# A change to a kernel

A Trainium2 kernel in raw Bass. Each change is traced through the code before it is run; then its result is given, and at the end why.

## The inputs

From the reference program:

~~~python
kernel_name = 'mk_flamingo_gated_d1_seqx_r8_055a3b'
~~~

The reference program's inputs, by name, type and shape:

~~~text
x: float32 [4, 256, 256]
ctx_2048: float32 [4, 256, 256]
g_xattn: float32 [1]
g_ffn: float32 [1]
L0_xattn_ln_w: float32 [256]
L0_xattn_ln_b: float32 [256]
L0_xattn_wq: float32 [2048, 256]
L0_xattn_wq_scale: float32 []
L0_xattn_q_in_scale: float32 [256]
L0_xattn_wqx: float32 [2048, 256]
L0_xattn_wqx_scale: float32 []
L0_xattn_qx_in_scale: float32 [256]
L0_xattn_wk: float32 [1024, 256]
L0_xattn_wk_scale: float32 []
L0_xattn_k_in_scale: float32 [256]
L0_xattn_wv: float32 [1024, 256]
L0_xattn_wv_scale: float32 []
L0_xattn_v_in_scale: float32 [256]
L0_xattn_w_kv_x: float32 [2048, 256]
L0_xattn_qln_w: float32 [128]
L0_xattn_qln_b: float32 [128]
L0_xattn_kln_w: float32 [128]
L0_xattn_kln_b: float32 [128]
L0_xattn_qxln_w: float32 [128]
L0_xattn_qxln_b: float32 [128]
L0_xattn_kxln_w: float32 [128]
L0_xattn_kxln_b: float32 [128]
L0_xattn_wproj: float32 [256, 4096]
L0_xattn_proj_w_scale: float32 []
L0_xattn_proj_in_scale: float32 []
L0_xattn_proj_smooth: float32 [4096]
L0_ffn_w_gate: float32 [256, 8]
L0_ffn_w1: float32 [8, 256, 512]
L0_ffn_w3: float32 [8, 256, 512]
L0_ffn_w2: float32 [8, 512, 256]
~~~

## The kernel

This version passes the check below. Parts that the changes do not touch are left out, as marked.

~~~python
from contextlib import ExitStack
import concourse.bass as bass
from concourse import mybir
P = 128
F32, F32R = mybir.dt.float32, mybir.dt.float32r
BF16, F16, I16 = mybir.dt.bfloat16, mybir.dt.float16, mybir.dt.int16
ALU = mybir.AluOpType
ACT = mybir.ActivationFunctionType
AX = mybir.AxisListType.X
EPS = 1e-5
FP8_MAX = 448.0
GRID = 2.0 ** -8
CLIP = FP8_MAX * GRID
ROUND7 = 1.5 * 2.0 ** 23 * 2.0 ** 7
WHOLE = 1.5 * 2.0 ** 23
C_LNW, C_LNB, C_INS, C_HLN, C_SMOOTH, C_SCAL = 0, 2, 4, 12, 20, 52
N_COLS = 60
S_WQ, S_WQX, S_WK, S_WV, S_PROJ, S_PIN, S_GX, S_GF = range(8)
def attention(nc, x, ctxT, wT, wkvT, wpT, cols, eye, acc, attn_gate, ident, col, half, spare, row_norm):
    B, S, H = x.shape
    T = B * S
    NT = T // P
    KT = H // P
    ST = S // P
    D = P
    G = 8
    BLK = 8 * D
    NC_C = 6
    HC = 2 * S
    es = ExitStack()
    with es:
        def sb(name, shape, dt=F32):
            return es.enter_context(nc.sbuf_tensor(name, shape, dt))
        def sem(name):
            return es.enter_context(nc.semaphore(name))
        def bank(name):
            return es.enter_context(nc.psum_tensor(name, [P, 512], F32))
# ... lines 38 to 46 left out
        QN = 2 * ST * NC_C * D
# ... lines 48 to 50 left out
        ctx_lo = sb("ctx_lo", [P, KT, T], F32R)
        w_raw = spare[:].rearrange("p (k c) -> p k c", k=KT)
        x1 = spare[:].rearrange("p (t h) -> p t h", t=NT)
        x1_stat6 = sb("x1_stat6", [P, NT, 6])
        x1_mv = sb("x1_mv", [P, NT, 2])
        x1_rstd = sb("x1_rstd", [P, NT])
        w_sum = sb("w_sum", [P, KT, NC_C])
        w_scale = sb("w_scale", [P, KT, 8])
        w_mean = sb("w_mean", [P, KT, NC_C])
        w_ring = sb("w_ring", [P, 2, 2, KT, BLK], F32R)
        wp_raw = sb("wp_raw", [P, 4, H])
# ... lines 62 to 76 left out
        probs = shared[:, 0:2 * 2 * S].rearrange("p (s t) -> p s t", s=2)
        pt_hi = sb("pt_hi", [P, ST * 2, S], F32R)
        pt_lo = sb("pt_lo", [P, ST * 2, S], F32R)
        y_bf = sb("y_bf", [P, 2, 2 * S], BF16)
        y16 = sb("y16", [P, 2, 2 * S], F16)
        cq = sb("cq", [P, 2, 2, 2 * S], F32R)
        gate = sb("gate", [P, 4])
        pj_a, pj_b = bank("pj_a"), bank("pj_b")
        s_bank = [bank("s_0"), bank("s_1")]
        t_bank = [bank("t_0"), bank("t_1")]
        o_bank, acc_bank = bank("o_bank"), bank("acc_bank")
        cols_loaded = sem("cols_loaded")
        x_loaded = [sem(f"x_loaded_{c}") for c in range(3)]
        ctx_loaded = [sem(f"ctx_loaded_{c}") for c in range(3)]
        w_loaded, wp_loaded = sem("w_loaded"), sem("wp_loaded")
        consts_ready, ln_stats, ln_chain, ln_rstd = sem("consts_ready"), sem("ln_stats"), sem("ln_chain"), sem("ln_rstd")
        z_ready, zt_done = sem("z_ready"), sem("zt_done")
        xq_y, xq_clip, xq_grid, xq_ready = sem("xq_y"), sem("xq_clip"), sem("xq_grid"), sem("xq_ready")
        ln_shift_part, ln_shift = sem("ln_shift_part"), sem("ln_shift")
        ctx_hi_done, ctx_split = sem("ctx_hi_done"), sem("ctx_split")
        w_summed, w_centred = sem("w_summed"), sem("w_centred")
        w_hi_done, w_ready = sem("w_hi_done"), sem("w_ready")
        wp_hi_done, wp_ready = sem("wp_hi_done"), sem("wp_ready")
        pj_done, stats_ready, var_eps, rstd_ready, normq_done, normkv_done = (
            sem("pj_done"), sem("stats_ready"), sem("var_eps"), sem("rstd_ready"),
            sem("normq_done"), sem("normkv_done"))
        tq_done, aff_done, qhi_done, khi_done, ksplit_done, qsplit_done, xsplit_done = (
            sem("tq_done"), sem("aff_done"), sem("qhi_done"), sem("khi_done"), sem("ksplit_done"),
            sem("qsplit_done"), sem("xsplit_done"))
        scores_done, max_done, exp_done, rsum_ready, probs_ready = (
            sem("scores_done"), sem("max_done"), sem("exp_done"), sem("rsum_ready"), sem("probs_ready"))
        pt_done, pthi_done, ptlo_done = sem("pt_done"), sem("pthi_done"), sem("ptlo_done")
        pv_done, o_read, clip_done, grid_done, cq_done = (
            sem("pv_done"), sem("o_read"), sem("clip_done"), sem("grid_done"), sem("cq_done"))
        out_done, acc_read = sem("out_done"), sem("acc_read")
        gated, x_reloaded, x1_ready = sem("gated"), sem("x_reloaded"), sem("x1_ready")
        x1_stats, x1_mean, x1_eps, x1_rstd_ready = sem("x1_stats"), sem("x1_mean"), sem("x1_eps"), sem("x1_rstd_ready")
        act_gate, w_meaned, w_scales_ready = sem("act_gate"), sem("w_meaned"), sem("w_scales_ready")
        ones_set, inverted = sem("ones_set"), sem("inverted")
        pool_gate, sync_gate, var_eps0 = sem("pool_gate"), sem("sync_gate"), sem("var_eps0")
        W_DMAS = 6
        U = B * G
# ... lines 119 to 122 left out
        def input_tile(n):
            c = min(n // 8, 2)
            i, w = n - 8 * c, (chunks[c][1] - chunks[c][0]) * P
            typ, k = (i // KT, i % KT) if c < 2 else (i % 4, i // 4)
            if c < 2:
                src = t_bank[c][:, k * w:(k + 1) * w]
                y, y_int = (homes[c].bitcast(d)[:, i * w:(i + 1) * w] for d in (BF16, F16))
            else:
                src = t_bank[k][:]
                home = (y_bf, y16)[i % 2]
                y, y_int = (home[:, i // 2 % 2, :].bitcast(d) for d in (BF16, F16))
            to = xq[:, typ, k, chunks[c][0] * P:chunks[c][1] * P]
            return c, typ * KT + k, src, y, y_int, to
        def above(value, least):
            return not isinstance(value, int) or value > least
        def below(unit):
            return not isinstance(unit, int) or unit < U
        def later(g, par, b, by):
            n = b + by
            return (g + n // B, (par + n // B) % 2, n % B)
        block = es.enter_context(nc.Block())
        def steps(step):
            for u in range(1, U):
                step(u // B, u // B % 2, u % B)
        @block.sync
        def _(sp):
# ... lines 149 to 151 left out
            def load_w(g):
                for blk, src, at, n in ((0, wq_v, g * 2 * D, 2), (2, wq_v, g * 2 * D + 2 * G * D, 2),
                                        (4, wq_v, g * D + 4 * G * D, 1), (7, wq_v, g * D + 5 * G * D, 1),
                                        (5, wkv_v, g * D, 1), (6, wkv_v, g * D + G * D, 1)):
                    sp.dma_start(w_raw[:, :, blk * D:(blk + n) * D],
                                 src[:, :, bass.ds(at, n * D)]).then_inc(w_loaded, 16)
            def load_wp(g):
                for a in range(2):
                    sp.dma_start(wp_raw[:, 2 * a:2 * a + 2, :],
                                 wp_v[:, bass.ds(g * 2 + a * 2 * G, 2), :]).then_inc(wp_loaded, 16)
            def load_x(c):
                t = slice(*chunks[c])
                sp.dma_start(acc[:, t], x.rearrange("b (s p) h -> p (b s) h", p=P)[:, t]).then_inc(x_loaded[c], 16)
            def load_ctx(c):
                t = slice(chunks[c][0] * P, chunks[c][1] * P)
                sp.dma_start(ctx_raw[:, :, t], ctxT.rearrange("(k p) t -> p k t", p=P)[:, :, t]).then_inc(ctx_loaded[c], 16)
# ... lines 168 to 187 left out
        def _(pe):
            def project_q(v, par, b, st, to=pj_a, free=None):
                n = 2 * v + st if free is None else free
                t0 = (b * ST + st) * P
                if above(n, 0):
                    pe.wait_ge(normq_done, n)
                for typ, c0 in ((0, 0), (1, 2 * D)):
                    for i, (k, part) in enumerate(((0, 0), (0, 1), (1, 0), (1, 1))):
                        m = pe.matmul(to[:, c0:c0 + 2 * D], xq[:, typ, k, t0:t0 + P],
                                      w_ring[:, par, part, k, c0:c0 + 2 * D], start=i == 0, stop=i == 3)
                m.then_inc(pj_done, 1)
            def project_kv(v, par, b, st, to=pj_b, free=None):
                n = 2 * v + st if free is None else free
                t0 = (b * ST + st) * P
                if above(n, 0):
# ... lines 203 to 212 left out
            def scores(u, b, a, st):
                f = 4 * u + 2 * a + st
                if st == 0 and a == 0:
                    pe.wait_ge(ksplit_done, u + 1)
                    pe.wait_ge(qsplit_done, u + 1)
                if st == 0 and a == 1:
                    pe.wait_ge(xsplit_done, u + 1)
                if above(f, 1):
# ... lines 221 to 228 left out
            def turn_probs(u, a, st):
                f = 4 * u + 2 * a + st
                pe.wait_ge(probs_ready, f + 1)
                if above(f, 0):
                    pe.wait_ge(ptlo_done, f)
                for kt in range(ST):
                    for h in range(2):
                        c = (kt * 2 + h) * P
                        m = pe.transpose(pt_bank[:, c:c + P], probs[:, st, h * S + kt * P:h * S + (kt + 1) * P], ident[:])
                m.then_inc(pt_done, 1)
            def turn_heads(u, b, i, to=hd_bank):
                if i < 2:
                    pe.wait_ge((normq_done, normkv_done)[i], 2 * u + 2)
                if u > 0:
                    pe.wait_ge(aff_done, 3 * u + i)
                for j, blk in enumerate(((0, 1), (4, 5), (2, 3))[i]):
                    for st in range(ST):
                        c = (j * ST + st) * P
                        m = pe.transpose(to[:, c:c + P], qn[:, b % 2, st, blk * D:(blk + 1) * D], ident[:])
                m.then_inc(tq_done, 1)
# ... lines 249 to 276 left out
            def turn_input(c):
                pe.wait_ge(z_ready, c + 1)
                if c == 2:
                    pe.wait_ge(xq_y, 16)
                for k in range(KT):
                    for j, t in enumerate(range(*chunks[c])):
                        to = t_bank[c][:, (k * 2 + j) * P:(k * 2 + j + 1) * P] if c < 2 else t_bank[k][:, j * P:(j + 1) * P]
                        m = pe.transpose(to, acc[:, t, k * P:(k + 1) * P], ident[:])
                m.then_inc(zt_done, 1)
# ... lines 286 to 324 left out
            def step(g, par, b):
                u = 4 * g + b
                gv, pv, bv = later(g, par, b, 2)
                bh = later(g, par, b, 1)[2]
                g1, p1, b1 = later(g, par, b, -1)
                g2, p2, b2 = later(g, par, b, -2)
                if above(u, 0):
                    turn_probs(u - 1, 1, 0)
                scores(u, b, 0, 0)
                scores(u, b, 0, 1)
                if below(u + 1):
                    turn_heads(u + 1, bh, 0)
                if below(u + 2):
                    if bv == 0:
                        pe.wait_ge(w_ready, gv + 1)
                    project_q(u + 2, pv, bv, 0)
                if above(u, 0):
                    turn_probs(u - 1, 1, 1)
                if below(u + 2):
                    project_kv(u + 2, pv, bv, 0)
                if above(u, 1):
                    out_project(g2, p2, b2, u - 2, 1)
                if above(u, 0):
                    values(u - 1, b1, 1)
                turn_probs(u, 0, 0)
                if below(u + 1):
                    turn_heads(u + 1, bh, 1)
                scores(u, b, 1, 0)
                scores(u, b, 1, 1)
                turn_probs(u, 0, 1)
                if below(u + 2):
                    project_q(u + 2, pv, bv, 1)
                    project_kv(u + 2, pv, bv, 1)
                values(u, b, 0)
                if above(u, 0):
                    out_project(g1, p1, b1, u - 1, 0)
                if below(u + 1):
                    turn_heads(u + 1, bh, 2)
# ... lines 363 to 370 left out
        def _(act):
            def square_q(v, st, src=pj_a):
                act.wait_ge(pj_done, 2 * (2 * v + st) + 1)
                for j in range(4):
                    act.activation(sq_junk[:, j, :], src[:, j * D:(j + 1) * D], ACT.Square, scale=float(D) ** -0.5,
                                   accum_out=ssq[:, st, j:j + 1])
            def square_kv(v, b, st, src=pj_b):
                act.wait_ge(pj_done, 2 * (2 * v + st) + 2)
                for j in range(2):
                    act.activation(sq_junk[:, 4 + j, :], src[:, j * D:(j + 1) * D], ACT.Square, scale=float(D) ** -0.5,
                                   accum_out=ssq[:, st, 4 + j:5 + j])
                if st == 0 and above(v, B - 1):
                    act.wait_ge(pv_done, 2 * v - 2 * B + 2)
                act.copy(v_hi[:, b, st, :], src[:, 2 * D:4 * D]).then_inc(stats_ready, 1)
            def exps(u, a, st):
                f = 4 * u + 2 * a + st
                act.wait_ge(max_done, f + 1)
                if above(f, 1):
                    act.wait_ge(pt_done, f - 1)
                for h in range(2):
                    e = act.activation(probs[:, st, h * S:(h + 1) * S], s_bank[st][:, h * S:(h + 1) * S], ACT.Exp,
                                       bias=nmax[:, st, h:h + 1], accum_out=psumm[:, st, h:h + 1])
                e.then_inc(exp_done, 1)
            def probs_hi(u, a, st):
                act.wait_ge(pt_done, 4 * u + 2 * a + st + 1)
                act.copy(pt_hi[:, :, st * P:(st + 1) * P],
                         pt_bank[:].rearrange("p (n s) -> p n s", n=4)).then_inc(pthi_done, 1)
            def affine(u, i, src=hd_bank):
                act.wait_ge(tq_done, 3 * u + i + 1)
                at = (0, 2 * HC, HC)[i]
                for w, c0, n in (((0, 0, HC),), ((2, 0, S), (3, S, S)), ((1, 0, HC),))[i]:
                    m = act.activation(qk[:, at + c0:at + c0 + n], src[:, c0:c0 + n], ACT.Identity,
                                       scale=head_w[:, 2 * w:2 * w + 1], bias=head_w[:, 2 * w + 1:2 * w + 2])
                m.then_inc(aff_done, 1)
            def smooth(g, u, a):
                n = 2 * u + a
                act.wait_ge(pv_done, n + 1)
                if not isinstance(n, int):
                    act.sem_inc(act_gate, 1)
                if above(n, 1):
                    act.wait_ge(clip_done, n - 1)
                    if not isinstance(n, int):
                        act.sem_inc(act_gate, 1)
                for h in range(2):
                    m = act.activation(y_bf[:, a, h * S:(h + 1) * S], o_bank[:, h * S:(h + 1) * S], ACT.Copy,
                                       scale=inv_smooth[:, bass.ds(g * 2 + a * 16 + h, 1)])
                m.then_inc(o_read, 1)
            def weights_hi(g, par, c):
                act.wait_ge(w_centred, 2 * g + (1 - c // 2 if g == 0 else c // 2) + 1)
                if c == 0 and g > 1:
                    act.wait_ge(pj_done, 16 * (g - 1))
                k, c0 = c // 2, (c % 2) * BLK // 2
                act.copy(w_ring[:, par, 0, k, c0:c0 + BLK // 2], w_raw[:, k, c0:c0 + BLK // 2]).then_inc(w_hi_done, 1)
            act.wait_ge(cols_loaded, 32)
            act.activation(gate[:, 0:1], col[:, C_SCAL + S_GX:C_SCAL + S_GX + 1], ACT.Tanh).then_inc(gated, 1)
            def affine_in(n):
                c, col_i, src, to, _, _ = input_tile(n)
                act.wait_ge(zt_done, c + 1)
                if n >= 20:
                    act.wait_ge(xq_ready, n - 3)
                act.activation(to, src, ACT.Identity, scale=in_scale[:, col_i:col_i + 1],
                               bias=in_shift[:, col_i:col_i + 1]).then_inc(xq_y, 1)
            def split_ctx(c):
                act.wait_ge(ctx_loaded[c], 16)
                t = slice(chunks[c][0] * P, chunks[c][1] * P)
                act.copy(ctx_hi[:, :, t], ctx_raw[:, :, t]).then_inc(ctx_hi_done, 1)
            def square(n):
                v, st = n // ST, n % ST
                if n >= 1:
                    act.wait_ge(stats_ready, n)
                if n >= 2:
                    act.wait_ge(rstd_ready, n - 1)
                square_q(v, st, early_banks[n][0])
                square_kv(v, v, st, early_banks[n][1])
# ... lines 445 to 485 left out
            def prepare(g, b, place):
                if g + 1 < G and b < 2:
                    c = 2 * b + place if g > 0 else (b - 1) * 9 + 2 * place
                    for n in ((c,) if g > 0 else (c, c + 1)):
                        if 0 <= n < 4:
                            weights_hi(g + 1, (g + 1) % 2, n)
            def step(g, par, b):
                u = 4 * g + b
                bv = (b + 2) % B
                g1 = later(g, par, b, -1)[0]
                affine(u, 2)
                if above(u, 0):
                    probs_hi(u - 1, 1, 0)
                prepare(g, b, 0)
                if below(u + 1):
                    affine(u + 1, 0)
                if above(u, 0):
                    exps(u, 0, 0)
                    probs_hi(u - 1, 1, 1)
                if below(u + 2):
                    square_q(u + 2, 0)
                    square_kv(u + 2, bv, 0)
                if above(u, 0):
                    exps(u, 0, 1)
                prepare(g, b, 1)
                if above(u, 0):
                    smooth(g1, u - 1, 1)
                probs_hi(u, 0, 0)
                if below(u + 1):
                    affine(u + 1, 1)
                probs_hi(u, 0, 1)
                exps(u, 1, 0)
                if below(u + 2):
                    square_q(u + 2, 1)
                    square_kv(u + 2, bv, 1)
                exps(u, 1, 1)
                smooth(g, u, 0)
# ... lines 523 to 527 left out
        def _(dve):
            def head_bc(r, n):
                return r.rearrange("p (n o) -> p n o", o=1).broadcast_to([P, n, D])
            def normalise_q(v, b, st, src=pj_a):
                dve.wait_ge(rstd_ready, 2 * v + st + 1)
                dve.tensor_tensor(qn[:, b % 2, st, 0:4 * D].rearrange("p (n d) -> p n d", d=D),
                                  src[:].rearrange("p (n d) -> p n d", d=D), head_bc(rstd[:, st, 0:4], 4),
                                  ALU.mult).then_inc(normq_done, 1)
            def normalise_kv(v, b, st, src=pj_b):
                dve.wait_ge(rstd_ready, 2 * v + st + 1)
                dve.tensor_tensor(qn[:, b % 2, st, 4 * D:6 * D].rearrange("p (n d) -> p n d", d=D),
                                  src[:, 0:2 * D].rearrange("p (n d) -> p n d", d=D),
                                  head_bc(rstd[:, st, 4:6], 2), ALU.mult)
                dve.tensor_tensor(v_lo[:, b, st, :], src[:, 2 * D:4 * D], v_hi[:, b, st, :].bitcast(F32),
                                  ALU.subtract).then_inc(normkv_done, 1)
            def split_heads(u, b, i):
                c = slice(*((0, HC), (2 * HC, 3 * HC), (HC, 2 * HC))[i])
                if i == 1:
                    dve.wait_ge(aff_done, 3 * u + 2)
                    dve.tensor_copy(qk_hi[:, b % 2, c], qk[:, c]).then_inc(khi_done, 1)
                    dve.wait_ge(khi_done, u + 1)
                else:
                    dve.wait_ge(qhi_done, 2 * u + 1 + i // 2)
                dve.tensor_tensor(qk_lo[:, b % 2, c], qk[:, c], qk_hi[:, b % 2, c].bitcast(F32),
                                  ALU.subtract).then_inc((qsplit_done, ksplit_done, xsplit_done)[i], 1)
            def row_max(u, a, st):
                dve.wait_ge(scores_done, 4 * u + 2 * a + st + 1)
                dve.tensor_reduce(nmax[:, st, :], s_bank[st][:].rearrange("p (h t) -> p h t", h=2), AX, ALU.max,
                                  negate=True).then_inc(max_done, 1)
            def row_sum(u, a, st):
                dve.wait_ge(exp_done, 4 * u + 2 * a + st + 1)
                dve.reciprocal(rsum[:, st, :], psumm[:, st, :]).then_inc(rsum_ready, 1)
            def probs_lo(u, a, st):
                dve.wait_ge(pthi_done, 4 * u + 2 * a + st + 1)
                c = slice(st * P, (st + 1) * P)
                dve.tensor_tensor(pt_lo[:, :, c], pt_bank[:].rearrange("p (n s) -> p n s", n=4),
                                  pt_hi[:, :, c].bitcast(F32), ALU.subtract).then_inc(ptlo_done, 1)
            def quantise(u, a):
                n = 2 * u + a
                if above(n, 1):
                    dve.wait_ge(cq_done, n - 1)
                dve.wait_ge(o_read, n + 1)
                dve.tensor_scalar(y16[:, a, :], y_bf[:, a, :], -CLIP, CLIP, ALU.max, ALU.min).then_inc(clip_done, 1)
                dve.wait_ge(clip_done, n + 1)
                dve.tensor_scalar(y16[:, a, :].bitcast(I16), y16[:, a, :].bitcast(I16), ROUND7, -ROUND7,
                                  ALU.add, ALU.add).then_inc(grid_done, 1)
            def accumulate(u, b):
                dve.wait_ge(out_done, u + 1)
                a = acc[:, b * ST:(b + 1) * ST, :].rearrange("p s h -> p (s h)")
                if u < B:
                    dve.tensor_copy(a, acc_bank[:]).then_inc(acc_read, 1)
                else:
                    dve.tensor_tensor(a, acc_bank[:], a, ALU.add).then_inc(acc_read, 1)
            def x1_tiles(b):
                tiles = range(b * ST, (b + 1) * ST)
# ... lines 583 to 585 left out
                for t in tiles:
                    dve.scalar_tensor_tensor(x1[:, t, :], acc[:, t, :], attn_gate[:, 0:1], x1[:, t, :],
                                             ALU.mult, ALU.add).then_inc(x1_ready, 1)
                for t in tiles:
                    dve.wait_ge(x1_ready, t + 1)
# ... lines 591 to 594 left out
            def x1_normalise(b):
                dve.wait_ge(x1_rstd_ready, b + 1)
                for t in range(b * ST, (b + 1) * ST):
                    dve.tensor_scalar(acc[:, t, :], x1[:, t, :], x1_mv[:, t, 0:1], x1_rstd[:, t:t + 1],
                                      ALU.subtract, ALU.mult).then_inc(row_norm, 1)
            def sum_weights(g, k):
                dve.wait_ge(w_loaded, 16 * W_DMAS * (g + 1))
                dve.tensor_reduce(w_sum[:, k], w_raw[:, k, 0:NC_C * D].rearrange("p (n d) -> p n d", d=D), AX,
                                  ALU.add).then_inc(w_summed, 1)
                dve.wait_ge(w_summed, KT * g + (1 - k if g == 0 else k) + 1)
                dve.tensor_scalar(w_mean[:, k], w_sum[:, k], -1.0 / D, None, ALU.mult).then_inc(w_meaned, 1)
            def centre_weights(g, k, blocks):
                dve.wait_ge(w_meaned, KT * g + (1 - k if g == 0 else k) + 1)
                for n in blocks:
                    w = w_raw[:, k, n * D:(n + 1) * D]
                    if n < NC_C:
                        m = dve.tensor_scalar(w, w, w_mean[:, k, n:n + 1], w_scale[:, k, n:n + 1], ALU.add, ALU.mult)
                    else:
                        m = dve.tensor_scalar(w, w, w_scale[:, k, n:n + 1], None, ALU.mult)
                if n == 7:
                    m.then_inc(w_centred, 1)
            def weights_lo(g, par, c):
                dve.wait_ge(w_hi_done, 4 * g + ((c + 2) % 4 if g == 0 else c) + 1)
                k, c0 = c // 2, (c % 2) * BLK // 2
                m = dve.tensor_tensor(w_ring[:, par, 1, k, c0:c0 + BLK // 2], w_raw[:, k, c0:c0 + BLK // 2],
                                      w_ring[:, par, 0, k, c0:c0 + BLK // 2].bitcast(F32), ALU.subtract)
                if c == (1 if g == 0 else 3):
                    m.then_inc(w_ready, 1)
            def row_stats(c):
                tiles = range(*chunks[c])
                dve.wait_ge(x_loaded[c], 16)
                for t in tiles:
                    dve.bn_stats(stat6[:, t, :], acc[:, t, :]).then_inc(ln_chain, 1)
                dve.wait_ge(ln_chain, tiles[-1] + 1)
                for t in tiles:
                    m = dve.bn_aggr(mv[:, t, :], stat6[:, t, :])
                m.then_inc(ln_stats, 1)
            def row_normalise(c):
                dve.wait_ge(ln_rstd, c + 1)
                for t in range(*chunks[c]):
                    m = dve.tensor_scalar(acc[:, t, :], acc[:, t, :], mv[:, t, 0:1], lnr[:, t:t + 1], ALU.subtract, ALU.mult)
                m.then_inc(z_ready, 1)
            def clip_in(n):
                _, _, _, y, to, _ = input_tile(n)
                dve.wait_ge(xq_y, n + 1)
                dve.tensor_scalar(to, y, -CLIP, CLIP, ALU.max, ALU.min).then_inc(xq_clip, 1)
            def round_in(n):
                to = input_tile(n)[4].bitcast(I16)
                dve.wait_ge(xq_clip, n + 1)
                dve.tensor_scalar(to, to, ROUND7, -ROUND7, ALU.add, ALU.add).then_inc(xq_grid, 1)
            def quantise_in(first, last):
                for n in range(first, last):
                    clip_in(n)
                    if n > first:
                        round_in(n - 1)
                round_in(last - 1)
            def ctx_rest(c):
                dve.wait_ge(ctx_hi_done, c + 1)
                t = slice(chunks[c][0] * P, chunks[c][1] * P)
                dve.tensor_tensor(ctx_lo[:, :, t], ctx_raw[:, :, t], ctx_hi[:, :, t].bitcast(F32),
                                  ALU.subtract).then_inc(ctx_split, 1)
            dve.memset(half[:], -0.5).then_inc(ones_set, 1)
            dve.memset(w_scale[:], 1.0).then_inc(ones_set, 1)
            row_stats(0)
            dve.wait_ge(cols_loaded, 32)
            dve.reciprocal(inv_in[:], col[:, C_INS:C_INS + 8]).then_inc(inverted, 1)
            dve.reciprocal(inv_smooth[:], col[:, C_SMOOTH:C_SMOOTH + 32]).then_inc(inverted, 1)
            for i in range(4):
                dve.tensor_scalar(head_w[:, 2 * i:2 * i + 2], col[:, C_HLN + 2 * i:C_HLN + 2 * i + 2],
                                  float(D) ** -0.5 if i < 2 else 1.0, None, ALU.mult)
            dve.wait_ge(inverted, 2)
            dve.tensor_scalar(inv_smooth[:], inv_smooth[:], GRID, None, ALU.mult)
            for i in range(4):
                v = inv_in[:, i * KT:(i + 1) * KT]
                dve.scalar_tensor_tensor(in_scale[:, i * KT:(i + 1) * KT], v, GRID, col[:, C_LNW:C_LNW + KT], ALU.mult, ALU.mult)
                m = dve.scalar_tensor_tensor(in_shift[:, i * KT:(i + 1) * KT], v, GRID, col[:, C_LNB:C_LNB + KT],
                                             ALU.mult, ALU.mult)
            m.then_inc(consts_ready, 1)
            row_normalise(0)
            row_stats(1)
            dve.wait_ge(ones_set, 2)
            for i, blks in enumerate(((0, 1), (2, 3), (4,), (7,))):
                for n in blks:
                    m = dve.tensor_tensor(w_scale[:, :, n], col[:, C_INS + i * KT:C_INS + (i + 1) * KT],
                                          col[:, C_SCAL + i:C_SCAL + i + 1].broadcast_to([P, KT]), ALU.mult)
            m.then_inc(w_scales_ready, 1)
            sum_weights(0, 1)
            sum_weights(0, 0)
            row_normalise(1)
            quantise_in(0, 8)
            weights_lo(0, 0, 2)
            weights_lo(0, 0, 3)
            weights_lo(0, 0, 0)
            weights_lo(0, 0, 1)
            ctx_rest(0)
            quantise_in(8, 16)
            row_stats(2)
            ctx_rest(1)
            normalise_q(0, 0, 0, early_banks[0][0])
            normalise_kv(0, 0, 0, early_banks[0][1])
            normalise_q(0, 0, 1, early_banks[1][0])
            normalise_kv(0, 0, 1, early_banks[1][1])
            ctx_rest(2)
            split_heads(0, 0, 0)
            split_heads(0, 0, 1)
            split_heads(0, 0, 2)
            quantise_in(16, 18)
            row_max(0, 0, 0)
            row_max(0, 0, 1)
            quantise_in(18, 20)
            row_sum(0, 0, 0)
            normalise_q(1, 1, 0, early_banks[2][0])
            normalise_kv(1, 1, 0, early_banks[2][1])
            quantise_in(20, 24)
            row_sum(0, 0, 1)
            probs_lo(0, 0, 0)
            row_max(0, 1, 0)
            row_max(0, 1, 1)
            normalise_q(1, 1, 1)
            normalise_kv(1, 1, 1)
            probs_lo(0, 0, 1)
            row_sum(0, 1, 0)
            row_sum(0, 1, 1)
            for k in range(KT):
                sum_weights(1, k)
            normalise_q(2, 2, 0, o_bank)
            normalise_kv(2, 2, 0, acc_bank)
            split_heads(1, 1, 0)
            split_heads(1, 1, 1)
            dve.wait_ge(gated, 1)
            dve.tensor_tensor(gate[:, 1:2], col[:, C_SCAL + S_PROJ:C_SCAL + S_PROJ + 1],
                              col[:, C_SCAL + S_PIN:C_SCAL + S_PIN + 1], ALU.mult).then_inc(gated, 1)
            dve.wait_ge(gated, 2)
            dve.tensor_tensor(attn_gate[:], gate[:, 0:1], gate[:, 1:2], ALU.mult).then_inc(gated, 1)
            def prepare(g, b, place):
                if b == 2 and g + 2 < G and place > 0:
                    sum_weights(g + 2, place)
                if b == 3 and g + 2 < G:
                    centre_weights(g + 2, 0, ((0, 1, 2, 3), (4, 5, 7))[place])
                if b == 0 and g > 0 and g + 1 < G:
                    centre_weights(g + 1, 1, ((0, 1, 2, 3), (4, 5, 7))[place])
            def step(g, par, b):
                u = 4 * g + b
                bv, bh = (b + 2) % B, (b + 1) % B
                prepare(g, b, 0)
                if above(u, 0):
                    quantise(u - 1, 0)
                if below(u + 1):
                    normalise_q(u + 1, bh, 1)
                if above(u, 0):
                    probs_lo(u - 1, 1, 0)
                if above(u, 0):
                    row_max(u, 0, 0)
                if below(u + 1):
                    normalise_kv(u + 1, bh, 1)
                if above(u, 0):
                    row_max(u, 0, 1)
                if above(u, 0):
                    probs_lo(u - 1, 1, 1)
                if above(u, 0):
                    row_sum(u, 0, 0)
                split_heads(u, b, 2)
                if below(u + 1):
                    split_heads(u + 1, bh, 0)
                if g + 1 < G and b == 1:
                    for c in ((0, 1) if g == 0 else (2,)):
                        weights_lo(g + 1, 1 - par, c)
                if b == 2 and g + 2 < G:
                    sum_weights(g + 2, 0)
                if above(u, 0):
                    row_sum(u, 0, 1)
                prepare(g, b, 1)
                if below(u + 2):
                    normalise_q(u + 2, bv, 0)
                probs_lo(u, 0, 0)
                if below(u + 2):
                    normalise_kv(u + 2, bv, 0)
                row_max(u, 1, 0)
                row_max(u, 1, 1)
                probs_lo(u, 0, 1)
                if above(u, 0):
                    quantise(u - 1, 1)
                row_sum(u, 1, 0)
                if above(u, 1):
                    accumulate(u - 2, (b - 2) % B)
                    if isinstance(u, int) and u - 2 >= U - B:
                        x1_tiles(b - 2)
                        if b > 2:
                            x1_normalise(b - 3)
                if below(u + 1):
                    split_heads(u + 1, bh, 1)
                if g + 1 < G and g > 0 and b == 0:
                    for c in (0, 1):
                        weights_lo(g + 1, 1 - par, c)
                if g + 1 < G and b == 1:
                    for c in ((2, 3) if g == 0 else (3,)):
                        weights_lo(g + 1, 1 - par, c)
                row_sum(u, 1, 1)
# ... lines 793 to 805 left out
        def _(pool):
            def wait(s, value):
                pool.wait_ge(s, value)
                if not isinstance(value, int):
                    pool.sem_inc(pool_gate, 1)
            def power(v, st):
                n = 2 * v + st
                wait(stats_ready, n + 1)
                pool.tensor_scalar(rstd[:, st, 0:6], ssq[:, st, 0:6], EPS, 1.0, ALU.add, ALU.mult).then_inc(var_eps, 1)
                wait(var_eps, n + 1)
                pool.tensor_tensor(rstd[:, st, 0:6], rstd[:, st, 0:6], half[:, 0:6], ALU.pow).then_inc(rstd_ready, 1)
            def scale_probs(u, a, st):
                wait(rsum_ready, 4 * u + 2 * a + st + 1)
                for h in range(2):
                    c = slice(h * S, (h + 1) * S)
                    m = pool.tensor_scalar(probs[:, st, c], probs[:, st, c], rsum[:, st, h:h + 1], 1.0,
                                           ALU.mult, ALU.mult)
                m.then_inc(probs_ready, 1)
            def heads_hi(u, b, i):
                wait(aff_done, 3 * u + i + 1)
                c = slice(i // 2 * HC, (i // 2 + 1) * HC)
                pool.tensor_scalar(qk_hi[:, b % 2, c], qk[:, c], 1.0, 1.0, ALU.mult, ALU.mult).then_inc(qhi_done, 1)
            def widen(u, b, a):
                wait(grid_done, 2 * u + a + 1)
                if above(u, 1):
                    wait(out_done, u - 1)
                pool.tensor_scalar(cq[:, b % 2, a, :], y16[:, a, :], 1.0 / GRID, 1.0, ALU.mult, ALU.mult)\
                    .then_inc(cq_done, 1)
            def x1_power(b):
                pool.wait_ge(x1_mean, (b + 1) * ST)
                r = x1_rstd[:, b * ST:(b + 1) * ST]
                pool.tensor_scalar(r, x1_mv[:, b * ST:(b + 1) * ST, 1], EPS, 1.0, ALU.add, ALU.mult).then_inc(x1_eps, 1)
                pool.wait_ge(x1_eps, b + 1)
                pool.tensor_tensor(r, r, half[:, 0:ST], ALU.pow).then_inc(x1_rstd_ready, 1)
            def wp_hi(g, par, a):
                if a == 0:
                    wait(wp_loaded, 32 * (g + 1))
                    if above(g, 1):
                        wait(out_done, 4 * (g - 1))
                n = slice(2 * a, 2 * a + 2)
                pool.tensor_scalar(wp_ring[:, par, 0, n], wp_raw[:, n], 1.0, 1.0, ALU.mult, ALU.mult).then_inc(wp_hi_done, 1)
            def wp_lo(g, par, a):
                wait(wp_hi_done, 2 * g + a + 1)
                n = slice(2 * a, 2 * a + 2)
                m = pool.tensor_tensor(wp_ring[:, par, 1, n], wp_raw[:, n], wp_ring[:, par, 0, n].bitcast(F32),
                                       ALU.subtract)
                if a == 1:
                    m.then_inc(wp_ready, 1)
            def row_power(c):
                t = slice(*chunks[c])
                pool.wait_ge(ln_stats, c + 1)
                pool.tensor_scalar(lnr[:, t], mv[:, t, 1], 1.0 + EPS, EPS * EPS, ALU.mult, ALU.add).then_inc(var_eps0, 1)
                pool.wait_ge(var_eps0, c + 1)
                pool.tensor_tensor(lnr[:, t], lnr[:, t], half[:, t], ALU.pow).then_inc(ln_rstd, 1)
            def row_shift():
                t = slice(*chunks[2])
                pool.wait_ge(ln_rstd, 3)
                pool.tensor_tensor(ln_mr[:, t], mv[:, t, 0], lnr[:, t], ALU.mult).then_inc(ln_shift_part, 1)
                pool.wait_ge(ln_shift_part, 1)
                pool.tensor_scalar(ln_mr[:, t], ln_mr[:, t], -1.0, 1.0, ALU.mult, ALU.mult).then_inc(ln_shift, 1)
            def centre(g, k):
                pool.wait_ge(w_meaned, KT * g + (1 - k if g == 0 else k) + 1)
                pool.wait_ge(w_scales_ready, 1)
                for n in range(NC_C):
                    w = w_raw[:, k, n * D:(n + 1) * D]
                    pool.tensor_scalar(w, w, w_mean[:, k, n:n + 1], w_scale[:, k, n:n + 1], ALU.add, ALU.mult)
                w = w_raw[:, k, 7 * D:8 * D]
                pool.tensor_scalar(w, w, w_scale[:, k, 7:8], 1.0, ALU.mult, ALU.mult).then_inc(w_centred, 1)
            def widen_in(n):
                y, to = input_tile(n)[4:]
                pool.wait_ge(xq_grid, n + 1)
                pool.tensor_scalar(to, y, 1.0 / GRID, 1.0, ALU.mult, ALU.mult).then_inc(xq_ready, 1)
            pool.wait_ge(ones_set, 1)
            row_power(0)
            row_power(1)
            centre(0, 1)
            centre(0, 0)
            for n in range(16):
                widen_in(n)
            row_power(2)
            row_shift()
            power(0, 0)
            pool.wait_ge(normkv_done, 1)
            power(0, 1)
            wp_hi(0, 0, 0)
            wp_hi(0, 0, 1)
            heads_hi(0, 0, 0)
            pool.wait_ge(normkv_done, 2)
            power(1, 0)
            heads_hi(0, 0, 2)
            for n in range(16, 20):
                widen_in(n)
            scale_probs(0, 0, 0)
            for n in range(20, 24):
                widen_in(n)
            scale_probs(0, 0, 1)
            pool.wait_ge(normkv_done, 3)
            power(1, 1)
            scale_probs(0, 1, 0)
            wp_lo(0, 0, 0)
            power(2, 0)
            heads_hi(1, 1, 0)
            centre(1, 0)
            centre(1, 1)
            power(2, 1)
            wp_lo(0, 0, 1)
            def step(g, par, b):
                u = 4 * g + b
                b1, bh = (b - 1) % B, (b + 1) % B
                prep = below(4 * g + 4)
                if above(u, 0):
                    scale_probs(u - 1, 1, 1)
                heads_hi(u, b, 2)
                if above(u, 0):
                    widen(u - 1, b1, 0)
                if prep:
                    if b >= 2:
                        wp_hi(g + 1, 1 - par, b - 2)
                if isinstance(u, int) and u == U - 1:
                    x1_power(0)
                if below(u + 1):
                    heads_hi(u + 1, bh, 0)
                if above(u, 0):
                    scale_probs(u, 0, 0)
                if below(u + 2):
                    power(u + 2, 0)
                if above(u, 0):
                    scale_probs(u, 0, 1)
                if above(u, 0):
                    widen(u - 1, b1, 1)
                scale_probs(u, 1, 0)
                if below(u + 2):
                    power(u + 2, 1)
                if prep:
                    if b >= 2:
                        wp_lo(g + 1, 1 - par, b - 2)
# ... lines 942 to 948 left out
def experts(nc, w_gate, w1, w3, w2, tables, out, acc, attn_gate, ident, col, half, spare, row_norm, x_hat, row_sum, SLOTS):
    NT, H = acc.shape[1:]
    E, _, I = w1.shape
    KT, IT = H // P, I // P
    TOP = 2
    CAP = 30.0
    es = ExitStack()
    with es:
        def sb(name, shape, dt=F32):
            return es.enter_context(nc.sbuf_tensor(name, shape, dt))
        def sem(name):
            return es.enter_context(nc.semaphore(name))
        def bank(name):
            return es.enter_context(nc.psum_tensor(name, [P, 512], F32))
# ... lines 963 to 979 left out
        before = sb("before", [P, P], BF16)
# ... lines 981 to 1029 left out
        def steps(eng, step):
            for n in range(3):
                step(n, n % 2)
            with eng.Fori(0, (SLOTS - 7) // 2) as pair:
                step(2 * pair + 3, 1)
                step(2 * pair + 4, 0)
            for n in range(SLOTS - 4, SLOTS):
                step(n, n % 2)
        def least(value, n):
            return not isinstance(value, int) or value >= n
        def loads(n, par):
            return 8 * (n - par) + 16
# ... lines 1042 to 1065 left out
        def _(pe):
            def turn_rows(n, par):
                pe.wait_ge(slot_loaded[par], loads(n, par))
                if least(n, 1):
                    pe.wait_ge(xt_ready, n)
                for k in range(KT):
                    m = pe.transpose(xt_bank[:, k * P:(k + 1) * P], xs[:, par, k * P:(k + 1) * P], ident[:])
                m.then_inc(xt_done, 1)
# ... lines 1074 to 1084 left out
            def turn_hidden(n, par):
                pe.wait_ge(hid_ready, n + 1)
                if least(n, 1):
                    pe.wait_ge(ht_ready, n)
                for j in range(IT):
                    m = pe.transpose(ht_bank[:, j * P:(j + 1) * P], hid[:, par, j * P:(j + 1) * P], ident[:])
                m.then_inc(ht_done, 1)
            def down(n, par):
                e = pe.value_load(slot_expert[0:1, bass.ds(n, 1)], min_val=0, max_val=E - 1)
                pe.wait_ge(ht_ready, n + 1)
                if least(n, 2):
                    pe.wait_ge(y_copied, n - 1)
                for j in range(IT):
                    m = pe.matmul(y_bank[par][:, 0:H], hidT[:, par, j * P:(j + 1) * P],
                                  w2_sb[:, bass.ds(e, 1), j, :].rearrange("p e i -> p (e i)"), start=j == 0, stop=j == IT - 1)
                m.then_inc(y_done, 1)
# ... lines 1101 to 1129 left out
            for n in range(TOP * NT):
                for part in range(2):
                    m = pe.matmul(y_bank[1][:, 0:SLOTS], at_place[:, n, :], id_slot[:, part, n, :],
                                  start=n == 0 and part == 0, stop=n == TOP * NT - 1 and part == 1)
            m.then_inc(tokens_found, 1)
            pe.wait_ge(weighed, 1)
            for n in range(TOP * NT):
                for part in range(3):
                    m = pe.matmul(y_bank[0][:, 0:SLOTS], at_place[:, n, :], scale_slot[:, part, n, :],
                                  start=n == 0 and part == 0, stop=n == TOP * NT - 1 and part == 2)
            m.then_inc(scales_found, 1)
            pe.wait_ge(slots_known, 1)
# ... lines 1142 to 1144 left out
            def step(n, par):
                if isinstance(n, int) and n == 0:
                    pe.wait_ge(scales_known, 1)
                    pe.wait_ge(tokens_known, 1)
                if not isinstance(n, int) or n + 2 < SLOTS:
                    turn_rows(n + 2, par)
                if not isinstance(n, int) or n + 1 < SLOTS:
                    hidden(n + 1, 1 - par)
                turn_hidden(n, par)
                if least(n, 1):
                    down(n - 1, 1 - par)
# ... lines 1156 to 1171 left out
            def rows_turned(n, par):
                act.wait_ge(xt_done, n + 1)
                if least(n, 2):
                    act.wait_ge(h_done, 2 * (n - 2) + 2)
                act.copy(xsT[:, par].rearrange("p k c -> p (k c)"), xt_bank[:, 0:KT * P]).then_inc(xt_ready, 1)
            rows_turned(0, 0)
            rows_turned(1, 1)
            def step(n, par):
                act.wait_ge(h_done, 2 * n + 1)
                if least(n, 2):
                    act.wait_ge(hid_ready, n - 1)
                act.activation(act_h[:, par, :], h1_bank[par][:], ACT.Silu).then_inc(silu_done, 1)
                if not isinstance(n, int) or n + 2 < SLOTS:
                    rows_turned(n + 2, par)
                act.wait_ge(ht_done, n + 1)
                if least(n, 2):
                    act.wait_ge(y_done, n - 1)
                act.copy(hidT[:, par, :], ht_bank[:]).then_inc(ht_ready, 1)
            steps(act, step)
        @block.vector
        def _(dve):
            chain = [0]
            def link(m):
                chain[0] += 1
                m.then_inc(routed, 1)
                dve.wait_ge(routed, chain[0])
            def over_e(v, n=NT):
                return v.rearrange("p (t o) -> p t o", o=1).broadcast_to([P, n, E])
            def over_rows(v, n=NT):
                return v.rearrange("p (o e) -> p o e", o=1).broadcast_to([P, n, E])
            def over_slots(v):
                return v.rearrange("p (n o) -> p n o", o=1).broadcast_to([P, TOP * NT, SLOTS])
# ... lines 1204 to 1220 left out
            link(m)
            dve.tensor_tensor(chosen[:], pick[:, 0], pick[:, 1], ALU.add).then_inc(chosen_ready, 1)
            dve.wait_ge(ranked, 1)
            link(dve.tensor_scalar(slots_of[:], y_bank[0][:, NT * E:(NT + 1) * E], 1.0 / P, (P - 1) / (2.0 * P), ALU.mult, ALU.add))
# ... lines 1225 to 1253 left out
            dve.tensor_scalar(slot_token[:], y_bank[1][:, 0:SLOTS], table[:, T_ROW:T_ROW + 1], float(NT * P),
                              ALU.add, ALU.add).then_inc(tokens_known, 1)
            dve.wait_ge(f_gated, 1)
            link(dve.tensor_scalar(factor[:], top[:, :, 0:TOP].rearrange("p t j -> p j t"), fgate[:, 0:1], None, ALU.mult))
# ... lines 1258 to 1269 left out
            def take_y(n, par):
                dve.wait_ge(y_done, n + 1)
                if least(n, 2):
                    dve.wait_ge(scattered, 16 * (n - 1))
                dve.tensor_scalar(y_sb[:, par, :], y_bank[par][:, 0:H], row_scale[:, bass.ds(n, 1)], None,
                                  ALU.mult).then_inc(y_copied, 1)
            def step(n, par):
                dve.wait_ge(silu_done, n + 1)
                dve.wait_ge(h_done, 2 * n + 2)
                if least(n, 2):
                    dve.wait_ge(ht_done, n - 1)
                dve.tensor_tensor(hid[:, par, :], h3_bank[par][:], act_h[:, par, :], ALU.mult).then_inc(hid_ready, 1)
                if least(n, 1):
                    take_y(n - 1, 1 - par)
# ... lines 1284 to 1286 left out
        def _(pool):
            pool.wait_ge(hat_stored, 32)
            pool.wait_ge(tokens_known, 1)
            def load(n, par):
                if n >= 2:
                    pool.wait_ge(xt_done, n - 1)
                pool.indirect_dma_start(xs[:, par, :], None, x_hat,
                                        bass.IndirectOffsetOnAxis(ap=slot_token[:, n:n + 1], axis=0)).then_inc(slot_loaded[par], 16)
            def scatter(n, par):
                pool.wait_ge(y_copied, n + 1)
                if n >= 1:
                    pool.wait_ge(scattered, 16 * n)
                pool.indirect_dma_start(row_sum, bass.IndirectOffsetOnAxis(ap=slot_token[:, n:n + 1], axis=0),
                                        y_sb[:, par, :], None, compute_op=ALU.add).then_inc(scattered, 16)
            for n in range(4):
                load(n, n % 2)
# ... lines 1303 to 1309 left out
def slot_count(tokens, experts):
    return (2 * tokens + experts * (P - 1)) // P
def block_kernel(nc, x, ctxT, wT, wkvT, wpT, cols, eye, w_gate, w1, w3, w2, tables, out):
    B, S, H = x.shape
    slots = slot_count(B * S, w1.shape[0])
    x_hat = nc.dram_tensor("x_hat", [B * S + P, H], F32).ap()
    row_sum = nc.dram_tensor("row_sum", [B * S + P, H], F32).ap()
    with (
        nc.sbuf_tensor("acc", [P, B * S // P, H], F32) as acc,
        nc.sbuf_tensor("attn_gate", [P, 1], F32) as attn_gate,
        nc.sbuf_tensor("ident", [P, P], F32) as ident,
        nc.sbuf_tensor("col", [P, N_COLS], F32) as col,
        nc.sbuf_tensor("half", [P, 8], F32) as half,
        nc.sbuf_tensor("spare", [P, B * S // P * H], F32) as spare,
        nc.semaphore("row_norm") as row_norm,
# ... lines 1325 to 1327 left out
def table_columns(experts, slots, rows):
    at, firsts = 0, []
    for width in (experts, experts * experts, slots, rows, P, 1, P):
        firsts.append(at)
        at += width
    return firsts
def tables(np, tokens, experts):
    earlier = np.tril(np.ones((experts, experts), np.float32), -1)
    flat = [np.arange(experts), earlier.ravel(), np.arange(slot_count(tokens, experts)),
            np.tile(np.arange(0, tokens, P), 2) - tokens, np.arange(P)]
    same = np.tile(np.concatenate(flat).astype(np.float32), (P, 1))
    return np.concatenate([same, np.arange(P, dtype=np.float32)[:, None], np.triu(np.ones((P, P), np.float32), 1)], axis=1)
def kernel(**inputs):
# ... lines 1341 to 1345 left out
    def per_tile(v):
        return v.reshape(-1, P).T
    def spread(v):
        return np.broadcast_to(v.reshape(1, 1), (P, 1))
# ... lines 1350 to 1371 left out
    args = [nc.dram_tensor(k, v.shape, mybir.dt.from_np(v.dtype), kind="ExternalInput").ap() for k, v in arrays.items()]
    out = nc.dram_tensor("out", i["x"].shape, F32, kind="ExternalOutput").ap()
# ... lines 1374 to 1377 left out
~~~

## The check

Each version is built for the chip and then run in the instruction-level simulator with its race detector on. The run must end, and the outputs must be finite and agree with the reference within bounds. A version can fail by a data race, a semaphore race, a deadlock, NaN or inf, wrong values, a read of memory that it has not written, or a refusal by the build. The simulator fills memory that was never written with NaN and refuses most reads of bytes that still belong to an earlier tile.

## Change 1, to the kernel above

~~~diff
--- before.py
+++ after.py
@@ -680,8 +680,10 @@
             m.then_inc(w_scales_ready, 1)
             sum_weights(0, 1)
             sum_weights(0, 0)
+            dve.wait_ge(w_scales_ready, 1)
+            centre_weights(0, 0, (0, 1, 2, 3, 4, 5, 7))
+            quantise_in(0, 8)
             row_normalise(1)
-            quantise_in(0, 8)
             weights_lo(0, 0, 2)
             weights_lo(0, 0, 3)
             weights_lo(0, 0, 0)
@@ -717,10 +719,12 @@
             row_sum(0, 1, 1)
             for k in range(KT):
                 sum_weights(1, k)
+            centre_weights(1, 0, (0, 1, 2, 3))
             normalise_q(2, 2, 0, o_bank)
             normalise_kv(2, 2, 0, acc_bank)
             split_heads(1, 1, 0)
             split_heads(1, 1, 1)
+            centre_weights(1, 0, (4, 5, 7))
             dve.wait_ge(gated, 1)
             dve.tensor_tensor(gate[:, 1:2], col[:, C_SCAL + S_PROJ:C_SCAL + S_PROJ + 1],
                               col[:, C_SCAL + S_PIN:C_SCAL + S_PIN + 1], ALU.mult).then_inc(gated, 1)
@@ -731,7 +735,7 @@
                     sum_weights(g + 2, place)
                 if b == 3 and g + 2 < G:
                     centre_weights(g + 2, 0, ((0, 1, 2, 3), (4, 5, 7))[place])
-                if b == 0 and g > 0 and g + 1 < G:
+                if b == (1 if g == 0 else 0) and g + 1 < G:
                     centre_weights(g + 1, 1, ((0, 1, 2, 3), (4, 5, 7))[place])
             def step(g, par, b):
                 u = 4 * g + b
@@ -879,12 +883,11 @@
             row_power(0)
             row_power(1)
             centre(0, 1)
-            centre(0, 0)
             for n in range(16):
                 widen_in(n)
+            power(0, 0)
             row_power(2)
             row_shift()
-            power(0, 0)
             pool.wait_ge(normkv_done, 1)
             power(0, 1)
             wp_hi(0, 0, 0)
@@ -905,8 +908,6 @@
             wp_lo(0, 0, 0)
             power(2, 0)
             heads_hi(1, 1, 0)
-            centre(1, 0)
-            centre(1, 1)
             power(2, 1)
             wp_lo(0, 0, 1)
             def step(g, par, b):
~~~

### Trace

1. The hunks, in order.
   - DVE preamble: adds a wait on `w_scales_ready` and `centre_weights(0, 0, ...)`, which writes `w_raw` k=0 and increments `w_centred`. `row_normalise(1)` moves behind `quantise_in(0, 8)`.
   - DVE: adds `centre_weights(1, 0, ...)` in two parts.
   - DVE `prepare`: g=0 now centres group 1, k=1 at b=1.
   - Pool: drops `centre(0, 0)` and moves `power(0, 0)` before `row_power(2)`.
   - Pool: drops `centre(1, 0)` and `centre(1, 1)`.

2. Are the new DVE operands ready? `centre_weights(0, 0)` waits `w_meaned` at 0 + (1 - 0) + 1 = 2. `sum_weights(0, 1)` gives 1 and `sum_weights(0, 0)` gives 2, both earlier on DVE. `w_scale` is covered by the added wait. The operands are SBUF fp32 with [P,1] scalars, as in the later DVE calls. This closes.

3. Are the increments complete? Group 0: Pool `centre(0, 1)` adds one, and DVE block 7 of k=0 adds one, total 2. Group 1: the preamble part (4, 5, 7) brings it to 3, and `prepare(0, 1, 1)` to 4. In the first part n ends at 3, so `if n == 7` adds nothing. Group 2 then gives 5 at g=0, b=3 and 6 at g=1, b=0; the middle and last groups keep two each. The totals match.

4. Can the group 1 waits deadlock? At g=0, b=1, Activation place 0 has c=0 and calls `weights_hi` for 0 and 1, needing `w_centred` 3, already supplied in the DVE preamble. DVE `weights_lo` 0 and 1 wait `w_hi_done` 5 and 6, both from place 0. DVE place 1 follows `row_sum(u, 0, 1)`, whose `exps(u, 0, 1)` precedes Activation place 1. That place needs 4 for slices 2 and 3, then DVE waits 7 and 8. No cycle here. `sum_weights(2, 0)` at b=2 follows the last DVE use of `w_mean` for group 1.

5. Does moving `row_normalise(1)` close a cycle? `quantise_in(0, 8)` needs `xq_y` 1 to 8. `affine_in(0..7)` needs `zt_done` 1, and `turn_input(0)` needs `z_ready` 1 from `row_normalise(0)`. Chunk 1 is not needed by those tiles. The Activation call order is in omitted lines, so only these printed dependencies are settled; they form no cycle.

6. Does moving `power(0, 0)` block Pool? It waits `stats_ready` 1 before Pool can supply `ln_rstd` 3 or `ln_shift`. A cycle would require Activation or PE to need chunk 2 before the first square. The relevant call order is omitted, so this remains unresolved and carries no verdict.

7. Who can meet the first `w_centred` wait? `weights_hi` uses `2 * g + (1 - c // 2 if g == 0 else c // 2) + 1`. For g=0, slices 2 and 3 of k=1 wait for 1; slices 0 and 1 of k=0 wait for 2. The wait of 1 therefore means that k=1 came first. Formerly Pool issued `centre(0, 1)` and then `centre(0, 0)`, one incrementer in FIFO order. Now Pool increments for k=1 and DVE for k=0.

8. Does another wait order these two? Pool's centre waits `w_meaned` 1 and `w_scales_ready`, with `row_power(0)` and `row_power(1)` ahead of it. DVE's centre waits `w_meaned` 2 and `w_scales_ready`. DVE awaits nothing from Pool's centre before its seven operations. The Trainium skill's overview page states that engines run in parallel and synchronize only through semaphores. Pool's late start can let DVE increment first; DVE's extra sum can let Pool increment first. Neither order is enforced.

9. What follows if DVE increments first? Activation passes the wait of 1 and copies `w_raw[:, 1, ...]` while Pool may still be writing its k=1 blocks in place. DVE's later `weights_lo` is gated by `w_hi_done`, not by Pool's centre. The wait of 2 protects k=0 only. So the count has lost its meaning, and a data race on `w_raw` is its consequence.

10. Weighing: the ambiguous wait exists on every schedule, since two unordered engines can each supply the first increment. The overlapping copy depends on timing, and the Pool cycle rests on omitted order. The forecast is a semaphore race on `w_centred` at group 0, with the `w_raw` data race as the nearest alternative report.

Verdict before the run: it fails with a semaphore race (chance of passing: 5 in 100).

### Result

The version failed with a semaphore race.

~~~text
SemaphoreRace: Activation (I-5109) waits for semaphore $125 w_centred >= 1, which can be met by Pool (I-9313) (incremented it to 1) and also by DVE (I-7138) (incremented it to 2): on hardware the wait may pass after either.
~~~

## Trying a fix

Steps 7 and 8 found this fault: Activation (I-5109) waits for `w_centred` >= 1, which Pool (I-9313) or DVE (I-7138) can supply. The repair must order DVE's group 0 increment after Pool's; a DVE wait just before block 7 does so and leaves the other blocks free.

~~~diff
--- before.py
+++ after.py
@@ -682,5 +682,7 @@
             sum_weights(0, 0)
             dve.wait_ge(w_scales_ready, 1)
-            centre_weights(0, 0, (0, 1, 2, 3, 4, 5, 7))
+            centre_weights(0, 0, (0, 1, 2, 3, 4, 5))
+            dve.wait_ge(w_centred, 1)
+            centre_weights(0, 0, (7,))
             quantise_in(0, 8)
             row_normalise(1)
~~~

DVE's only group 0 increment now follows Pool's, so the count of 1 means k=1 and 2 means both halves; totals stay the same. From other engines, Pool's `centre(0, 1)` needs only `ones_set`, `ln_stats` 2, `w_meaned` 1 and `w_scales_ready`, all issued earlier on DVE, so the new wait closes no cycle. The remaining risk is a deadlock through `power(0, 0)` ahead of `row_power(2)`, which rests on left-out Activation and PE order. Chance of passing: 77 in 100.

The patched version passed the check.

The run confirms that DVE's group 0 increment no longer competes with Pool's, and that the forecast deadlock through `power(0, 0)`, which rested on left-out lines, does not occur; the patched version was not run on a chip. The patch cures the fault. DVE's block 7 and all its later work now wait for Pool's `centre(0, 1)`. Ordering the two increments was not the only repair, though the try says that it must be done: waiting for 2 on every group 0 slice in `weights_hi` would need both increments, in either order (not run).

## Why change 1 failed

The rule behind the message: when two increments can each satisfy a wait, one must be ordered after the wait or after the increments that the wait counted. Before the change Pool issued both group 0 increments, `centre(0, 1)` first, so its queue order gave the value 1 its meaning.

A chip could be harmed too (not run): the skill's overview says engines run in parallel and synchronize only through semaphores. If DVE came first, Activation could copy `w_raw[:, 1]` while Pool was still centring it.

The trace in hindsight. The forecast was right, and by the right cause; steps 7 and 8 decided it.

Step 9's clause "The wait of 2 protects k=0 only" holds for the copies: in group 0 each engine increments once, so 2 needs both, but only the slices of k=0 wait for 2. Its race on `w_raw` is a possible consequence, which the message does not report.

Steps 5 and 6 met omitted Activation order. The patched version settles both as far as deadlock goes: it keeps `row_normalise(1)` behind `quantise_in(0, 8)` and `power(0, 0)` ahead of `row_power(2)`, and its run ended and passed.

To carry over. When part of a job moves to another engine but keeps incrementing the same semaphore, check every wait value below the combined total: each increment that the wait does not count and that can satisfy it instead must be ordered after the wait, or after the increments that the wait counts.
